# A change to a kernel

A Trainium2 kernel in raw Bass. Each change is traced through the code before it is run; then its result is given, and at the end why.

## The inputs

From the reference program:

~~~python
kernel_name = 'mk_adj_preln_d4_adj_r2_0abb9e'
~~~

The reference program's inputs, by name, type and shape:

~~~text
x: float32 [2048, 128]
adj: float32 [2048, 2048]
L0_gnn_W: float32 [128, 128]
L0_gnn_b: float32 [128]
L1_gnn_W1: float32 [64, 128]
L1_gnn_W2: float32 [64, 64]
L1_gnn_W3: float32 [64, 128]
L1_gnn_U1: float32 [2, 128, 128]
L1_gnn_U2: float32 [2, 128, 128]
L1_gnn_ln_g: float32 [128]
L1_gnn_ln_b: float32 [128]
L2_gnn_W: float32 [128, 128]
L3_gnn_weight: float32 [128, 128]
L3_gnn_bias: float32 [128]
~~~

## The kernel

This version passes the check below. Parts that the changes do not touch are left out, as marked.

~~~python
from contextlib import ExitStack, contextmanager
import numpy as np
import concourse.bass as bass
from concourse import mybir
ALU = mybir.AluOpType
ACT = mybir.ActivationFunctionType
AX = mybir.AxisListType
F32 = mybir.dt.float32
I32 = mybir.dt.int32
U8 = mybir.dt.uint8
P = 128
N = 2048
NT = N // P
DA = 64
BK = 512
G = BK // P
NB = NT // G
STEPS = 2
TOP_P = 0.9
LN_EPS = 1e-5
# ... lines 21 to 30 left out
UNIT = 2 * P
UNITS = N // UNIT
# ... lines 33 to 45 left out
W1T, W3T, W2T, U1T, U2T, L2WT, L3WT = 0, 1, 2, 3, 5, 7, 8
B0, LNG, LNB, B3 = 0, 1, 2, 3
class Steps:
    def __init__(self, eng, sem):
        self.eng, self.sem, self.base, self.n = eng, sem, 0, 0
    def put(self, ins):
        ins.then_inc(self.sem, 1)
        self.n += 1
    def wait(self, back=0):
        self.eng.wait_ge(self.sem, self.base + self.n - back)
# ... lines 56 to 58 left out
    def settle(self):
        self.eng.sem_inc(self.sem, 1)
        self.n += 1
    @contextmanager
    def loop(self, i, trips, each):
        at = self.base + self.n
        self.base, self.n = at + i * each, 0
        yield
        assert self.n == each, (self.n, each)
        self.base, self.n = at + trips * each, 0
def over(ap, shape):
    return ap.unsqueeze(2).to_broadcast(shape)
def gnn_kernel(nc, x, adj, W0, b0, W1, W2, W3, U1, U2, ln_g, ln_b, L2W, L3W, b3, out):
    x_rows = x.rearrange("(t p) c -> p t c", p=P)
    out_rows = out.rearrange("(t p) c -> p t c", p=P)
    adj_tiles = adj.rearrange("(t p) j -> p t j", p=P)
    keep_x1 = nc.dram_tensor("keep_x1", [N, P], F32).ap().rearrange("(t p) c -> p t c", p=P)
# ... lines 76 to 79 left out
    with ExitStack() as ctx:
        def sb(name, shape, dt=F32):
            return ctx.enter_context(nc.sbuf_tensor(name, shape, dt))
        def sem(name):
            return ctx.enter_context(nc.semaphore(name))
        AT = sb("AT", [P, UNITS, NT, UNIT])
        row = AT[:, :, :, :].rearrange("p u j c -> p (u j c)").rearrange("p (r n) -> p r n", n=N)
        EA = sb("EA", [P, G, N])
        EB = row[:, 0:G, :]
        K = sb("K", [P, NT, P])
        hr = sb("hr", [P, NT, P])
        R = sb("R", [P, NT, P])
        XT = sb("XT", [P, N])
        XR = XT[:, :].rearrange("p (t c) -> p t c", c=P)
        keys = K[0:DA, :, :].rearrange("p t c -> p (t c)")
        ST = [sb(f"ST{i}", [P, BK]) for i in range(2)]
        T = sb("T", [P, G, P])
        WT = sb("WT", [P, 9, P])
        BC = sb("BC", [P, 4, P])
        ident = sb("ident", [P, P])
# ... lines 100 to 116 left out
        xaT = row[:, 7, :]
# ... lines 118 to 125 left out
        nd = sb("nd", [P, NT])
        cs = sb("cs", [P, NT])
        es = sb("es", [P, NT])
        esc = sb("esc", [P, NT])
        Dn = sb("Dn", [P, NT])
# ... lines 131 to 133 left out
        sm = sb("sm", [P, 6, G])
        negmax = sb("negmax", [P, 2, G])
        mxv = sb("mxv", [P, 2])
        Z = sb("Z", [P, 2, G])
        ksum4 = sb("ksum4", [P, 4])
# ... lines 139 to 142 left out
        soft, num, den, pa, pb, ahead, seen8, after, f_old = [se[:, m, :] for m in range(9)]
# ... lines 144 to 165 left out
        h3_rows = [T, U[:, 3 * G:4 * G, :]]
        kept_pos = [U[:, G * (q + 1):G * (q + 2), :] for q in range(2)]
        hy = EA[:, 1, 2 * BK:2 * BK + 12 * NT].rearrange("p (m t) -> p m t", t=NT)
        sqj = EA[:, 3, 0:BK].rearrange("p (k c) -> p k c", c=P)
        hm = EA[:, 1, 2 * BK + 12 * NT:2 * BK + 13 * NT].bitcast(I32)
        PS = ctx.enter_context(nc.psum_tensor("PS", [P, 8, BK], F32))
        def bank(b):
            return PS[:, b, :]
        def halves(b):
# ... lines 175 to 191 stand in the diff
         af_out, out_ok, bc_dma, root_ok, z_summed, h3_sq, mx_sq, sure_steps,
         ksum_ok, mean_mm, mean_ok, lnz_ok, gap_ok, guess_steps, guess_ok,
         cs_ok, at_saved, un_half, un_st, un_t, un_row, un_pr, un_z, th_ok, sum_ok, roots_ok, fin_sq, bias_ok, h2_t, h2_st, hw_mm, x2_ok) = [sem(n) for n in names.split()]
# ... lines 195 to 200 stand in the diff
                    "act": (h_st, s_out, ps_st, mx_sb), "dve": (ps_row,)}
        def start_at_one(eng, name):
            for s in one_from[name]:
                eng.sem_inc(s, 1)
# ... lines 205 to 208 left out
        def natural(t):
            s = t % (2 * G)
            return EA[:, s, :] if s < G else EB[:, s - G, :]
# ... lines 212 to 217 stand in the diff
            return 2 * ((2 * G - 1) * (gi - gi // NB - 1) + G * m)
        block = ctx.enter_context(nc.Block())
        raw = hr
        small = [(W0s, W0), (BC[:, B0, :], b0.unsqueeze(0).to_broadcast([P, P])), (raw[0:DA, 0, :], W1),
                 (raw[0:DA, 1, :], W3), (raw[0:DA, 2, 0:DA], W2), (raw[:, 3, :], U1[0]), (raw[:, 4, :], U1[1]),
                 (raw[:, 5, :], U2[0]), (raw[:, 6, :], U2[1]), (raw[:, 7, :], L2W), (raw[:, 8, :], L3W)]
        def blk_tiles(i):
            return bass.ds(i * G, G)
        @block.sync
        def _(sp):
            for s in range(G):
# ... lines 229 to 239 stand in the diff
            sp.wait_ge(at_t, 4 * NT)
            sp.dma_start(EA[:, 3, :], deg_dram.rearrange("t p -> (t p)").unsqueeze(0).to_broadcast([P, N]))\
              .then_inc(deg_d2, 16)
# ... lines 243 to 251 stand in the diff
            for u in range(2 * UNITS + 1):
                if u < 2 * UNITS:
                    c = COLUMNS[u]
# ... lines 255 to 259 left out
                if 0 < u <= UNITS:
# ... lines 261 to 263 left out
                    sp.dma_start(keep_z[:, 2 * c:2 * c + 2, :], T[:, 2 * q:2 * q + 2, :]).then_inc(z_dma, 16)
            sp.wait_ge(z_dma, UNITS * 16)
            def back(u):
                sp.dma_start(AT[:, u, :, :], keep_at[:, u, :, :]).then_inc(at_back[u // 2], 16)
# ... lines 268 to 274 stand in the diff
            for t in range(G):
                if t == G - 1:
                    sp.wait_ge(z_summed, 1)
                natural_load(t)
            sp.wait_ge(sum_ok, sums_by(2 * NB - 1, 1) + 2 * (G - 1))
            for n, src in ((1, ln_g), (2, ln_b), (3, b3)):
                sp.dma_start(BC[:, n, :], src.unsqueeze(0).to_broadcast([P, P])).then_inc(bc_dma, 16)
# ... lines 282 to 361 left out
        def _(pe):
            def turn(dst, src):
                p = src.shape[0]
                return pe.transpose(dst, src, ident[0:p, 0:p])
            start_at_one(pe, "pe")
            pe.wait_ge(ident_ok, 1)
            with pe.Fori(0, NB) as i:
                for s in range(G):
                    t = i * G + s
                    pe.wait_ge(nat_in[s], 16 * (i + 1))
                    for b in range(4):
                        pe.wait_ge(at_out, 4 * t + b + 1)
                        for k in range(4):
                            j = 4 * b + k
                            tr = turn(bank(4 + b)[:, k * P:(k + 1) * P], EA[:, s, j * P:(j + 1) * P])
                        tr.then_inc(at_t, 1)
                    if s == 2:
                        pe.wait_ge(h_ready, i + 1)
                        pe.wait_ge(h_st, 1 + i)
                        for k in range(4):
                            tr = turn(bank(0)[:, k * P:(k + 1) * P], T[:, k, :])
                        tr.then_inc(h_t, 1)
                    if s == 3:
                        pe.wait_ge(h_st, 1 + i + 1)
                        pe.wait_ge(s_out, 1 + i)
                        pe.wait_ge(in_small, 16 * len(small))
                        for k in range(4):
                            mm = pe.matmul(bank(1)[:, k * P:(k + 1) * P], ST[0][:, k * P:(k + 1) * P], W0s,
                                           start=True, stop=True)
                        mm.then_inc(s_mm, 1)
            pe.wait_ge(at_out, 4 * NT + 4)
            turn(bank(4)[:, 0:DA], raw[0:DA, 0, :])
            turn(bank(4)[:, P:P + DA], raw[0:DA, 1, :])
            turn(bank(4)[0:DA, 2 * P:2 * P + DA], raw[0:DA, 2, 0:DA])
            turn(bank(4)[:, 3 * P:4 * P], raw[:, 3, :])
            for k in range(4):
                turn(bank(5)[:, k * P:(k + 1) * P], raw[:, 4 + k, :])
# ... lines 399 to 427 stand in the diff
                    pe.wait_ge(un_row, UNITS)
                if u > 0:
                    pe.wait_ge(un_st, u)
                    pe.wait_ge(un_row, min(u, UNITS))
                left = hr if p == 0 else Xf
                for j in range(NT):
                    if j % HALF == 0:
                        pe.wait_ge(slab_in[j // HALF], 16 * (u + 1))
                    mm = pe.matmul(bank(6)[:, 2 * P:4 * P], left[:, j, :], slab[:, j, :],
                                   start=(j == 0), stop=(j == NT - 1))
                    if j == HALF - 1:
                        mm.then_inc(un_half, 1)
# ... lines 440 to 443 left out
                mm.then_inc(un_half, 1)
            def unit_rows(u):
# ... lines 446 to 448 left out
                if p == 0:
                    for k in range(2):
                        tr = turn(bank(6)[:, (2 + k) * P:(3 + k) * P], st[:, k * P:(k + 1) * P])
                    tr.then_inc(un_t, 1)
                if u > 0:
                    pe.wait_ge(un_z, u)
                for k in range(2):
                    mm = pe.matmul(bank(7)[:, (2 + k) * P:(3 + k) * P], st[:, k * P:(k + 1) * P], WT[:, U1T + p, :],
# ... lines 457 to 465 stand in the diff
                    pe.wait_ge(s_out, 1 + NB)
                    pe.wait_ge(deg_s, 1)
# ... lines 468 to 473 stand in the diff
                src = XT if step == 0 else xaT
                gi = NB * step + g
                if gi - 1 in BOTH:
                    pe.wait_ge(exp_ok, G * gi)
                if gi > 0:
                    pe.wait_ge(q_out, gi)
                if gi > 2:
                    pe.wait_ge(z_ok, G * (gi if g == 0 else gi - 2))
                issued = units_by(NB * step + (1 if g == 3 else 0))
                if g == 2:
                    issued += min(G, UNITS_IN[NB * step])
                if issued > 0:
                    pe.wait_ge(un_z, issued)
                pe.matmul(bank(7)[0:DA, :], WT[:, W1T, 0:DA], src[:, g * BK:(g + 1) * BK], start=True, stop=True)\
                  .then_inc(t1_mm, 1)
                pe.wait_ge(t1_out, gi + 1)
                pe.matmul(bank(7)[0:DA, :], WT[0:DA, W2T, 0:DA], ST[0][0:DA, :], start=True, stop=True)\
                  .then_inc(q_mm, 1)
            def means(step, g):
                gi = NB * step + g
                pe.wait_ge(q_out, gi + 1)
                pe.wait_ge(ksum_ok, step + 1)
                if gi > 0:
                    pe.wait_ge(mean_ok, gi)
                for k in range(G):
# ... lines 499 to 504 stand in the diff
                if gi in BOTH:
                    used = G * gi + k - 1 if k > 1 else G * gi
                else:
                    used = G * gi + k
                if used > 0:
                    pe.wait_ge(exp_ok, used)
                if gi in BOTH and k == 1:
                    pe.wait_ge(mean_ok, gi + 1)
                for n in range(4):
                    mm = pe.matmul(bank(half(gi, k) + n), ST[1][0:DA, k * P:(k + 1) * P],
                                   keys[:, n * BK:(n + 1) * BK],
                                   start=True, stop=True)
                mm.then_inc(logits_ok, 1)
# ... lines 518 to 523 left out
            def result_turned(step, g, k):
# ... lines 525 to 530 left out
                src = xa_rows[:, G * g + k, :] if step == 0 else T[:, k, :]
                turn(bank(7)[:, 0:P], src).then_inc(ex_turned, 1)
            def projected(step, g, k):
                pe.wait_ge(exT_ok, G * (NB * step + g) + k + 1)
                aT = xaT[:, (G * g + k) * P:(G * g + k + 1) * P] if step == 0 else xa2T[:, k * P:(k + 1) * P]
                mm = pe.matmul(bank(7)[:, P:2 * P], aT, WT[:, U2T + step, :], start=True, stop=(step == 0))
# ... lines 537 to 539 left out
            def attend(step, g, k, between=None):
# ... lines 541 to 548 left out
                def turns(b):
# ... lines 550 to 554 left out
                    for n in range(4):
                        j = 4 * b + n
                        tr = turn(bank(4 + b % 2)[:, n * P:(n + 1) * P], cands[k][:, j * P:(j + 1) * P])
                    tr.then_inc(e_turned, 1)
                def mults(b):
# ... lines 560 to 563 left out
                    for n in range(4):
                        j = 4 * b + n
                        mm = pe.matmul(bank(6)[:, 0:P], stg[b % 2][:, n * P:(n + 1) * P], left[:, j, :],
# ... lines 567 to 581 left out
                mults(3)
                if k == G - 1:
# ... lines 584 to 603 stand in the diff
                for g in range(NB):
                    more = g < NB - 1
                    if g > 0 and more:
                        logits(step, g + 1, 1)
                    for k in range(G):
                        if g > 0:
                            attend(step, g - 1, k, (lambda: logits(step, g + 1, k + 1)) if more and 0 < k < G - 1 else None)
                        else:
                            if k > 0:
                                logits(step, 1, k)
# ... lines 614 to 625 left out
            def multiplied(t):
                here, count = natural_in(t)
                pe.wait_ge(here, count)
                pe.wait_ge(h2_ok, t // G + 1)
                for n in range(4):
                    mm = pe.matmul(bank(n), hr[:, t, :], natural(t)[:, n * BK:(n + 1) * BK],
# ... lines 632 to 655 left out
            def own_part(b):
                for k in range(4):
                    mm = pe.matmul(bank(b)[:, k * P:(k + 1) * P], XT[:, (b * G + k) * P:(b * G + k + 1) * P],
                                   WT[:, L2WT, :], start=True, stop=True)
                mm.then_inc(hw_mm, 1)
            def combined(i, part):
                q = i % 2
                if part == 0:
                    pe.wait_ge(ps_st, 1 + NB + i + 1)
                    pe.wait_ge(ps_row, 1 + NB + i)
                    for k in range(4):
                        tr = turn(bank(6)[:, k * P:(k + 1) * P], ST[q][:, k * P:(k + 1) * P])
                    tr.then_inc(ps_t, 1)
                elif part == 1:
                    pe.wait_ge(h3_ok, i + 1)
                    pe.wait_ge(x2_ok, NB)
                    for k in range(4):
                        tr = turn(bank(1)[:, k * P:(k + 1) * P], h3_rows[q][:, k, :])
                    tr.then_inc(h3_t, 1)
                else:
                    pe.wait_ge(h3_st, 1 + i)
                    pe.wait_ge(mx_sb, 1 + i)
                    for k in range(4):
                        mm = pe.matmul(bank(2)[:, k * P:(k + 1) * P], hs[:, k * P:(k + 1) * P], WT[:, L3WT, :],
                                       start=True, stop=True)
                    mm.then_inc(mx_mm, 1)
            PARTS = {1: 0, 11: 1, 14: 2}
            for i in range(NB):
                b = ORDER[i]
                pe.wait_ge(ps_st, 1 + NB + i - 1)
# ... lines 686 to 692 stand in the diff
                        own_part(ORDER[j // G])
                    if i > 0 and j in PARTS:
                        combined(i - 1, PARTS[j])
                mm.then_inc(ps_mm, 1)
            for part in range(3):
                combined(NB - 1, part)
            def last_rows(b):
                q = b % 2
                pe.wait_ge(ps_st, 1 + 2 * NB + b + 1)
                if b > 1:
                    pe.wait_ge(ps_row, 1 + 2 * NB + b - 1)
                    pe.wait_ge(fin_sq, G * (b - 1))
                for k in range(4):
                    tr = turn(bank(6 + q)[:, k * P:(k + 1) * P], ST[q][:, k * P:(k + 1) * P])
                tr.then_inc(ps_t, 1)
            for b in range(NB):
# ... lines 709 to 715 stand in the diff
                        last_rows(b - 1)
                mm.then_inc(ps_mm, 1)
            last_rows(NB - 1)
        @block.scalar
        def _(act):
            def settle():
                act.sem_inc(act_steps, 1)
            def copy(dst, src):
                return act.activation(dst, src, ACT.Copy)
            start_at_one(act, "act")
            act.preload_act_table_set("natural_log_exp_and_others")
# ... lines 727 to 735 stand in the diff
                        copy(AT[:, bass.ds(2 * i + s // 2, 1), 4 * b:4 * b + 4, s % 2 * P:s % 2 * P + P]
                             .rearrange("p u j c -> p (u j) c"), rows(4 + b)).then_inc(at_out, 1)
                    if s == 2:
                        act.wait_ge(h_t, 1 + i + 1)
                        act.wait_ge(s_mm, 1 + i)
                        copy(ST[0][:, :], bank(0)).then_inc(h_st, 1)
                    if s == 3:
                        act.wait_ge(s_mm, 1 + i + 1)
                        settle()
                        copy(R[:, blk_tiles(i), :], rows(1)).then_inc(s_out, 1)
            act.wait_ge(wt_t, 1)
            copy(WT[:, 0, 0:DA], bank(4)[:, 0:DA]).then_inc(wt_ok, 1)
            copy(WT[:, 1, 0:DA], bank(4)[:, P:P + DA]).then_inc(wt_ok, 1)
            copy(WT[0:DA, 2, 0:DA], bank(4)[0:DA, 2 * P:2 * P + DA]).then_inc(wt_ok, 1)
            copy(WT[:, 3, :], bank(4)[:, 3 * P:4 * P]).then_inc(wt_ok, 1)
            copy(WT[:, 4:8, :], rows(5)).then_inc(wt_ok, 1)
# ... lines 752 to 778 stand in the diff
                copy(ST[0][0:DA, :], bank(7)[0:DA, :]).then_inc(t1_out, 1)
                act.wait_ge(q_mm, gi + 1)
                copy(ST[1][0:DA, :], bank(7)[0:DA, :]).then_inc(q_out, 1)
            def unit_sums(u):
# ... lines 783 to 785 left out
                copy(unit_st[u % 2], bank(6)[:, 2 * P:4 * P]).then_inc(un_st, 1)
# ... lines 787 to 831 left out
            def sums_below(step, g, m, tiles):
# ... lines 833 to 838 left out
                for k in tiles:
                    for f, func in enumerate((ACT.Relu, ACT.Sign)):
                        if n > 1:
                            act.wait_ge(sum_ok, n - 1)
                        act.activation(act_junk[f], E[:, k, :], func, scale=-1.0, bias=th[:, k:k + 1],
                                       accum_out=below[:, f, k:k + 1]).then_inc(sum_ok, 1)
                        n += 1
            def attend(step, g, k, between=None):
                gi = NB * step + g
                def result_out(k):
                    c = G * gi + k
                    act.wait_ge(ex_turned, c + 1)
                    dst = xaT[:, (G * g + k) * P:(G * g + k + 1) * P] if step == 0 else xa2T[:, k * P:(k + 1) * P]
# ... lines 852 to 855 left out
                for b in range(4):
# ... lines 857 to 860 left out
                    copy(stg[b % 2], bank(4 + b % 2)).then_inc(e_copied, 1)
# ... lines 862 to 866 left out
                if step == 1 and g == 0 and k == 0:
                    act.wait_ge(z_dma, UNITS * 16)
                dst = xa_rows[:, G * g + k, :] if step == 0 else T[:, k, :]
                act.activation(dst, bank(6)[:, 0:P], ACT.Copy, scale=rS[:, g % 2, k:k + 1]).then_inc(ex_ok, 1)
# ... lines 871 to 883 stand in the diff
                queries(step, 1)
                u = sum(UNITS_IN[:NB * step])
                for g in range(NB):
                    last = sum(UNITS_IN[:NB * step + g + 1])
                    more = g < NB - 1
                    def unit_next():
                        nonlocal u
# ... lines 891 to 959 left out
            for b in range(NB):
# ... lines 961 to 967 left out
                for k in range(G):
                    act.activation(sqj[:, k, :], rows(6 + q)[:, k, :], ACT.Square,
                                   accum_out=sm[:, 0, k:k + 1]).then_inc(fin_sq, 1)
# ... lines 971 to 973 left out
        def _(dve):
            v = Steps(dve, dve_steps)
            GP = [P, G, P]
            def tt(o, x0, x1, op):
                return dve.tensor_tensor(o, x0, x1, op)
            def ts(o, x0, s1, op1, s2=None, op2=None):
                return dve.tensor_scalar(o, x0, s1, s2, op1, op2) if op2 is not None else \
                    dve.tensor_scalar(o, x0, s1, None, op1)
            def stt(o, x0, s, op0, x1, op1, **k):
# ... lines 983 to 1026 stand in the diff
            v(dve.reciprocal(ri[:, :], rs[:, :]))
# ... lines 1028 to 1069 stand in the diff
            more = [dve.alloc_register(f"more{i}") for i in range(4)]
            dve.reg_mov(rounds, 0)
            t_, lo, hi = new[:, 0, :], br[:, 0, :], br[:, 7, :]
            f_hi, weights = br[:, 5, :], br[:, 3:5, :]
            def twice(ap):
                return ap.unsqueeze(1).to_broadcast([P, 2, G])
# ... lines 1076 to 1082 left out
            def row_max(gi, k, odd=0):
                par, b = gi % 2, half(gi, odd)
                dve.wait_ge(logits_ok, G * gi + k + 1)
# ... lines 1086 to 1094 stand in the diff
                ts(mean, PS[:, 6, MEANS + G * par:MEANS + G * par + G], 1.0 / N, ALU.mult).then_inc(mean_ok, 1)
            def guess_gap(gi):
                par = gi % 2
                dve.wait_ge(mean_ok, gi + 1)
# ... lines 1099 to 1101 left out
                v(tt(gap, lnz, mean, ALU.subtract))
                v(ts(gap, gap, 1e-6, ALU.max, 30.0, ALU.min))
                tt(top_ln, gap, lnz, ALU.add).then_inc(gap_ok, 1)
            def guess_first(gi):
                q = guess_of[gi % 2]
                dve.wait_ge(exp_ok, G * gi + G)
# ... lines 1108 to 1141 left out
                def put(self, ins):
                    ins.then_inc(self.sem, 1)
                    self.n += 1
                def wait(self, back=0):
                    dve.wait_ge(self.sem, self.at + (self.n - back))
# ... lines 1147 to 1149 left out
                def settle(self):
                    dve.sem_inc(self.sem, 1)
                    self.n += 1
# ... lines 1153 to 1682 left out
~~~

## The check

Each version is built for the chip and then run in the instruction-level simulator with its race detector on. The run must end, and the outputs must be finite and agree with the reference within bounds. A version can fail by a data race, a semaphore race, a deadlock, NaN or inf, wrong values, a read of memory that it has not written, or a refusal by the build. The simulator fills memory that was never written with NaN and refuses most reads of bytes that still belong to an earlier tile. The race detector takes semaphore waits and drains, with what follows from them, as order. Queue order serves between TensorE's matmuls and transposes, except in the row-tile case below; on another engine it does not order a compute instruction's write after an earlier compute instruction's read, whatever the distance. It also counts as data races, when nothing orders them, two engines on one PSUM bank and 32-partition quadrant, reads included; two matmuls from different row tiles of one tiling mode into one bank and quadrant; and two Pool instructions in which different Q7 cores both read or both write the same 16 partitions, the cores being counted from each operand's start partition. A wait on an engine's compute instruction covers its earlier compute instructions. Most reads of SBUF or PSUM bytes last written under another tensor's name are refused, padding included.

## Change 1, to the kernel above

~~~diff
--- before.py
+++ after.py
@@ -175,17 +175,17 @@
             return PS[:, b, :].rearrange("p (a c) -> p a c", c=UNIT)
         def rows(b):
             return PS[:, b, :].rearrange("p (k c) -> p k c", c=P)
-        names = """in_x in_small ident_ok expo_ok wt_t wt_ok nat_sum at_t at_out pw_in pw_out h_ready h_t h_st
+        names = """in_x in_small ident_ok expo_ok wt_t wt_ok nat_sum nat_act at_t at_out pw_in pw_out h_ready h_t h_st
             s_mm s_out nd_ok deg_t deg_s deg_d1 deg_d2 y_ok ps_mm ps_st ps_t ps_u ps_row ps_z z_dma
-            sums x1_dma late_in dve_steps act_steps pool_steps k_mm k_out t1_mm t1_out q_mm q_out
+            sums x1_ok late_in dve_steps act_steps pool_steps k_mm k_out t1_mm t1_out q_mm q_out
             logits_ok negmax_ok exp_ok round_steps kept_ok e_turned e_copied ex_mm ex_ok
             ex_turned exT_ok z_mm z_ok m_mm h2_ok m_st m_t xc_ok xc_t xc_st xc_mm h3_ok h3_t h3_st
             mx_mm mx_sb af_in af_out out_ok bc_dma root_ok z_summed h3_sq mx_sq
             sure_steps ksum_ok mean_mm mean_ok lnz_ok gap_ok guess_steps guess_ok
             cs_ok at_saved un_half un_st un_t un_row un_pr un_z th_ok sum_ok roots_ok fin_sq bias_ok h2_t h2_st hw_mm x2_ok"""
-        (in_x, in_small, ident_ok, expo_ok, wt_t, wt_ok, nat_sum, at_t, at_out, pw_in, pw_out,
+        (in_x, in_small, ident_ok, expo_ok, wt_t, wt_ok, nat_sum, nat_act, at_t, at_out, pw_in, pw_out,
          h_ready, h_t, h_st, s_mm, s_out, nd_ok, deg_t, deg_s, deg_d1, deg_d2, y_ok, ps_mm, ps_st,
-         ps_t, ps_u, ps_row, ps_z, z_dma, sums, x1_dma, late_in, dve_steps, act_steps, pool_steps,
+         ps_t, ps_u, ps_row, ps_z, z_dma, sums, x1_ok, late_in, dve_steps, act_steps, pool_steps,
          k_mm, k_out, t1_mm, t1_out, q_mm, q_out, logits_ok, negmax_ok, exp_ok, round_steps,
          kept_ok, e_turned, e_copied, ex_mm, ex_ok, ex_turned, exT_ok, z_mm, z_ok,
          m_mm, h2_ok, m_st, m_t, xc_ok, xc_t, xc_st, xc_mm, h3_ok, h3_t, h3_st, mx_mm, mx_sb, af_in,
@@ -195,6 +195,7 @@
         slab_in = [sem(f"slab_in{i}") for i in range(2)]
         nat_in = [sem(f"nat_in{i}") for i in range(G)]
         nat_eb = [sem(f"nat_eb{i}") for i in range(G)]
+        x1_dma = [sem(f"x1_dma{i}") for i in range(NB)]
         at_back = [sem(f"at_back{i}") for i in range(NB)]
         out_done = [sem(f"out_done{i}") for i in range(2)]
         one_from = {"pe": (s_mm, h_t, ps_t, xc_mm, mx_mm, h3_t),
@@ -212,6 +213,11 @@
         def natural_in(t):
             s = t % (2 * G)
             return (nat_in[s], 16 * (NB + 1 + t // (2 * G))) if s < G else (nat_eb[s - G], 16 * (1 + t // (2 * G)))
+        def summed_by_act(t):
+            return t % (2 * G) == 2 * G - 1
+        def row_sum_done(t):
+            by_act = sum(summed_by_act(s) for s in range(t + 1))
+            return (nat_act, by_act) if summed_by_act(t) else (nat_sum, t + 1 - by_act)
         def half(gi, k):
             return 4 * (k % 2) if gi in BOTH else 0
         def sums_by(gi, m=0):
@@ -229,11 +235,11 @@
                 sp.dma_start(EA[:, s, :], adj_tiles[:, s, :]).then_inc(nat_in[s], 16)
                 if s == 0:
                     sp.dma_start(K[:, :, :], x_rows).then_inc(in_x, 16)
-            with sp.Fori(1, NB) as i:
-                for s in range(G):
-                    sp.wait_ge(at_t, (i * G + s - G + 1) * 4)
-                    sp.wait_ge(nat_sum, i * G + s - G + 1)
-                    sp.dma_start(EA[:, s, :], adj_tiles[:, bass.ds(i * G + s, 1), :]).then_inc(nat_in[s], 16)
+            for t in range(G, NT):
+                done, count = row_sum_done(t - G)
+                sp.wait_ge(at_t, 4 * (t - G + 1))
+                sp.wait_ge(done, count)
+                sp.dma_start(EA[:, t % G, :], adj_tiles[:, t, :]).then_inc(nat_in[t % G], 16)
             sp.wait_ge(deg_s, 1)
             sp.dma_start(deg_dram, ST[1][0:NT, 0:P]).then_inc(deg_d1, 16)
             sp.wait_ge(deg_d1, 16)
@@ -243,9 +249,9 @@
             sp.wait_ge(at_out, 4 * NT + 4)
             with sp.Fori(0, UNITS) as u:
                 sp.dma_start(keep_at[:, bass.ds(u, 1), :, :], AT[:, bass.ds(u, 1), :, :]).then_inc(at_saved, 16)
-            with sp.Fori(0, NB) as i:
-                sp.wait_ge(h_ready, NB + i + 1)
-                sp.dma_start(keep_x1[:, blk_tiles(i), :], K[:, blk_tiles(i), :]).then_inc(x1_dma, 16)
+            for b in range(NB):
+                sp.wait_ge(x1_ok, b + 1)
+                sp.dma_start(keep_x1[:, b * G:(b + 1) * G, :], K[:, b * G:(b + 1) * G, :]).then_inc(x1_dma[b], 16)
             sp.wait_ge(at_saved, 16 * UNITS)
             sp.wait_ge(cs_ok, 1)
             sp.wait_ge(ps_mm, NB)
@@ -268,7 +274,8 @@
             def natural_load(t):
                 sp.dma_start(natural(t), adj_tiles[:, t, :]).then_inc(natural_in(t)[0], 16)
             sp.wait_ge(exp_ok, 2 * NT)
-            sp.wait_ge(x1_dma, 16 * NB)
+            for b in range(NB):
+                sp.wait_ge(x1_dma[b], 16)
             sp.dma_start(K[:, :, :], keep_x1).then_inc(late_in, 16)
             sp.wait_ge(kept_ok, 2 * NB - 1)
             sp.dma_start(z1r, keep_z).then_inc(late_in, 16)
@@ -399,29 +406,14 @@
             turn(bank(6)[:, 0:P], raw[:, 8, :]).then_inc(wt_t, 1)
             pe.wait_ge(nd_ok, 1)
             turn(bank(2)[0:NT, 0:P], nd[:, :]).then_inc(deg_t, 1)
-            def passes(p, left, unit_diagonal):
-                def rows_out(b, q):
-                    pe.wait_ge(ps_st, 1 + NB * p + b + 1)
-                    pe.wait_ge(ps_row, 1 + NB * p + b)
-                    for k in range(4):
-                        tr = turn(bank(6)[:, k * P:(k + 1) * P], ST[q][:, k * P:(k + 1) * P])
-                    tr.then_inc(ps_t, 1)
-                for i in range(NB // 2):
-                    for q in range(2):
-                        b = 2 * i + q
-                        pe.wait_ge(ps_st, 1 + NB * p + 2 * i)
-                        for j in range(NT):
-                            mm = pe.matmul(halves(4 + q), left[:, j, :], AT[:, 2 * b:2 * b + 2, j, :],
-                                           start=(j == 0), stop=(j == NT - 1))
-                            if unit_diagonal and j == 0:
-                                for k in range(4):
-                                    pe.matmul(bank(4 + q)[:, k * P:(k + 1) * P],
-                                              left[:, 4 * b + k, :],
-                                              ident[:, :], start=False, stop=False)
-                            if q == 1 and j == 3:
-                                rows_out(2 * i, 0)
-                        mm.then_inc(ps_mm, 1)
-                    rows_out(2 * i + 1, 1)
+            def first_rows(b):
+                q = b % 2
+                pe.wait_ge(ps_st, 1 + b + 1)
+                if b > 0:
+                    pe.wait_ge(ps_row, 1 + b)
+                for k in range(4):
+                    tr = turn(bank(6)[:, k * P:(k + 1) * P], ST[q][:, k * P:(k + 1) * P])
+                tr.then_inc(ps_t, 1)
             def unit_sums(u):
                 p, c = u // UNITS, COLUMNS[u]
                 if u == UNITS:
@@ -457,9 +449,7 @@
                                    start=True, stop=True)
                 mm.then_inc(un_pr, 1)
             pe.wait_ge(wt_ok, 6)
-            pe.wait_ge(y_ok, 1)
-            passes(0, R, True)
-            for b in range(NB):
+            def hr_turned(b):
                 pe.wait_ge(h_ready, NB + b + 1)
                 if b == 0:
                     pe.wait_ge(h_st, 1 + NB)
@@ -468,6 +458,35 @@
                 for k in range(4):
                     tr = turn(bank(b)[:, k * P:(k + 1) * P], hr[:, 4 * b + k, :])
                 tr.then_inc(h_t, 1)
+            def keys_of(n):
+                pe.wait_ge(h_st, 1 + NB + n + 1)
+                pe.matmul(bank(n)[0:DA, :], WT[:, W3T, 0:DA], XT[:, n * BK:(n + 1) * BK],
+                          start=True, stop=True).then_inc(k_mm, 1)
+            def first_query():
+                pe.matmul(bank(7)[0:DA, :], WT[:, W1T, 0:DA], XT[:, 0:BK], start=True, stop=True).then_inc(t1_mm, 1)
+            def second_query():
+                pe.wait_ge(t1_out, 1)
+                pe.matmul(bank(7)[0:DA, :], WT[0:DA, W2T, 0:DA], ST[0][0:DA, :], start=True, stop=True)\
+                  .then_inc(q_mm, 1)
+            MEANWHILE = {3: lambda: first_rows(2), 4: lambda: hr_turned(0), 5: lambda: hr_turned(1),
+                         7: lambda: keys_of(0), 8: lambda: keys_of(1), 9: first_query}
+            for b in range(NB):
+                if b > 1:
+                    pe.wait_ge(ps_st, 1 + b - 1)
+                for j in range(NT):
+                    if b == 0 and j % G == 0:
+                        pe.wait_ge(y_ok, j // G + 1)
+                    mm = pe.matmul(halves(4 + b % 2), R[:, j, :], AT[:, 2 * b:2 * b + 2, j, :],
+                                   start=(j == 0), stop=(j == NT - 1))
+                    if 0 < b < NB - 1 and j == 3:
+                        first_rows(b - 1)
+                    if b == NB - 1 and j in MEANWHILE:
+                        MEANWHILE[j]()
+                mm.then_inc(ps_mm, 1)
+            hr_turned(2)
+            first_rows(NB - 1)
+            second_query()
+            keys_of(2)
             def units_by(gi):
                 return sum(UNITS_IN[:gi])
             def queries(step, g):
@@ -499,6 +518,9 @@
                     mm = pe.matmul(bank(6)[:, MEANS + G * (gi % 2) + k:MEANS + G * (gi % 2) + k + 1],
                                    ST[1][0:DA, k * P:(k + 1) * P], ksum[0:DA, :], start=True, stop=True)
                 mm.then_inc(mean_mm, 1)
+            def logit_part(k, n):
+                return pe.matmul(bank(4 * k + n), ST[1][0:DA, k * P:(k + 1) * P], keys[:, n * BK:(n + 1) * BK],
+                                 start=True, stop=True)
             def logits(step, g, k):
                 gi = NB * step + g
                 pe.wait_ge(q_out, gi + 1)
@@ -584,20 +606,34 @@
                     result_turned(step, g, k)
                     projected(step, g, k)
             for step in range(STEPS):
-                src = XT if step == 0 else xaT
-                for n in range(4):
-                    if step == 0:
-                        pe.wait_ge(h_st, 1 + NB + n + 1)
-                    elif n == 0:
-                        pe.wait_ge(exp_ok, NT)
-                        pe.wait_ge(exT_ok, NT)
-                    pe.matmul(bank(n)[0:DA, :], WT[:, W3T, 0:DA], src[:, n * BK:(n + 1) * BK],
-                              start=True, stop=True).then_inc(k_mm, 1)
-                queries(step, 0)
-                means(step, 0)
-                pe.wait_ge(k_out, 4 * (step + 1))
-                for k in range(G):
-                    logits(step, 0, k)
+                if step == 0:
+                    pe.wait_ge(q_out, 1)
+                    for n in range(3):
+                        pe.wait_ge(k_out, n + 1)
+                        logit_part(0, n)
+                        if n < 2:
+                            logit_part(1, n)
+                    hr_turned(3)
+                    keys_of(3)
+                    pe.wait_ge(k_out, 4)
+                    logit_part(0, 3).then_inc(logits_ok, 1)
+                    logit_part(1, 3)
+                    means(0, 0)
+                    pe.wait_ge(mean_ok, 1)
+                    logit_part(1, 2).then_inc(logits_ok, 1)
+                    for k in range(2, G):
+                        logits(0, 0, k)
+                else:
+                    pe.wait_ge(exp_ok, NT)
+                    pe.wait_ge(exT_ok, NT)
+                    for n in range(4):
+                        pe.matmul(bank(n)[0:DA, :], WT[:, W3T, 0:DA], xaT[:, n * BK:(n + 1) * BK],
+                                  start=True, stop=True).then_inc(k_mm, 1)
+                    queries(step, 0)
+                    means(step, 0)
+                    pe.wait_ge(k_out, 4 * (step + 1))
+                    for k in range(G):
+                        logits(step, 0, k)
                 queries(step, 1)
                 means(step, 1)
                 logits(step, 1, 0)
@@ -686,7 +722,7 @@
                 pe.wait_ge(at_back[b], 16 if b == 1 else 32)
                 for j in range(NT):
                     if i == 0 and j % G == 0:
-                        pe.wait_ge(y_ok, 2 + j // G)
+                        pe.wait_ge(y_ok, NB + 1 + j // G)
                     mm = pe.matmul(halves(4 + i % 2), R[:, j, :], AT[:, 2 * b:2 * b + 2, j, :],
                                    start=(j == 0), stop=(j == NT - 1))
                     if i == 0 and j % G == G - 1:
@@ -709,7 +745,7 @@
                 pe.wait_ge(ps_st, 1 + 2 * NB + b - 1)
                 for j in range(NT):
                     if j % G == 0:
-                        pe.wait_ge(y_ok, 2 + NB + j // G)
+                        pe.wait_ge(y_ok, 2 * NB + 1 + j // G)
                     mm = pe.matmul(halves(4 + b % 2), XR[:, j, :], AT[:, 2 * b:2 * b + 2, j, :],
                                    start=(j == 0), stop=(j == NT - 1))
                     if b > 0 and j == 3:
@@ -727,9 +763,16 @@
             for dst, src in small:
                 act.dma_start(dst, src).then_inc(in_small, 16)
             act.sem_inc(at_out, 4)
-            with act.Fori(0, NB) as i:
+            row_junk = ST[1][:, :].bitcast(U8)
+            for i in range(NB):
                 for s in range(G):
                     t = i * G + s
+                    if summed_by_act(t):
+                        done, count = row_sum_done(t)
+                        act.wait_ge(nat_in[s], 16 * (i + 1))
+                        if count > 1:
+                            act.wait_ge(done, count - 1)
+                        act.activation(row_junk, EA[:, s, :], ACT.Copy, accum_out=nd[:, t:t + 1]).then_inc(done, 1)
                     for b in range(4):
                         act.wait_ge(at_t, 4 * t + b + 1)
                         settle()
@@ -752,27 +795,45 @@
             copy(WT[:, 8, :], bank(6)[:, 0:P]).then_inc(wt_ok, 1)
             act.wait_ge(deg_t, 1)
             copy(ST[1][0:NT, 0:P], bank(2)[0:NT, 0:P]).then_inc(deg_s, 1)
-            def block_out(p, i, q, waits):
-                b = 2 * i + q
-                act.wait_ge(ps_mm, NB * p + b + 1)
-                for s, v in waits:
-                    act.wait_ge(s, 1 + v + 2 * i)
-                copy(ST[q][:, :], bank(4 + q)).then_inc(ps_st, 1)
-            act.wait_ge(deg_d1, 16)
-            with act.Fori(0, NB // 2) as i:
-                for n in range(8):
-                    j = 8 * i + n
-                    col = AT[:, :, bass.ds(j, 1), :].rearrange("p u j c -> p u (j c)")
-                    act.activation(EA[:, n % 2, :].rearrange("p (u c) -> p u c", c=UNIT), col, ACT.Copy, accum_out=cs[:, bass.ds(j, 1)])\
-                       .then_inc(sums, 1)
-                    if n % 2 == 1:
-                        act.wait_ge(sums, 8 * i + n + 1)
-                        settle()
-                for q in range(2):
-                    block_out(0, i, q, [(ps_t, 0)])
-            for b in range(NB):
+            def column_sums(j0, j1):
+                for j in range(j0, j1):
+                    if j > 1:
+                        act.wait_ge(sums, j - 1)
+                    act.activation(EA[:, j % 2, :].rearrange("p (u c) -> p u c", c=UNIT), AT[:, :, j, :], ACT.Copy,
+                                   accum_out=cs[:, j:j + 1]).then_inc(sums, 1)
+            def first_out(b):
+                act.wait_ge(ps_mm, b + 1)
+                act.wait_ge(ps_t, 1 + b - 1)
+                copy(ST[b % 2][:, :], bank(4 + b % 2)).then_inc(ps_st, 1)
+            def hr_turned(b):
                 act.wait_ge(h_t, 1 + NB + b + 1)
                 copy(XT[:, b * BK:(b + 1) * BK], bank(b)).then_inc(h_st, 1)
+            def keys_of(step, n):
+                act.wait_ge(k_mm, 4 * step + n + 1)
+                act.activation(keys[:, n * BK:(n + 1) * BK], bank(n)[0:DA, :], ACT.Copy,
+                               accum_out=ksum4[0:DA, n:n + 1]).then_inc(k_out, 1)
+            act.wait_ge(deg_d1, 16)
+            SUMS_BY = (0, 6, 11, 16)
+            for b in range(NB - 1):
+                column_sums(SUMS_BY[b], SUMS_BY[b + 1])
+                first_out(b)
+            hr_turned(0)
+            hr_turned(1)
+            for n in range(2):
+                act.wait_ge(x1_dma[n], 16)
+                keys_of(0, n)
+            act.wait_ge(t1_mm, 1)
+            copy(ST[0][0:DA, :], bank(7)[0:DA, :]).then_inc(t1_out, 1)
+            first_out(NB - 1)
+            hr_turned(2)
+            act.wait_ge(q_mm, 1)
+            copy(ST[1][0:DA, :], bank(7)[0:DA, :]).then_inc(q_out, 1)
+            for n in range(2, NB):
+                if n == 3:
+                    hr_turned(3)
+                act.wait_ge(x1_dma[n], 16)
+                keys_of(0, n)
+            act.wait_ge(sums, NT)
             def queries(step, g):
                 gi = NB * step + g
                 act.wait_ge(t1_mm, gi + 1)
@@ -871,13 +932,10 @@
                 if k == G - 1:
                     result_out(k)
             for step in range(STEPS):
-                if step == 0:
-                    act.wait_ge(x1_dma, 16 * NB)
-                for n in range(4):
-                    act.wait_ge(k_mm, 4 * step + n + 1)
-                    act.activation(keys[:, n * BK:(n + 1) * BK], bank(n)[0:DA, :], ACT.Copy,
-                                   accum_out=ksum4[0:DA, n:n + 1]).then_inc(k_out, 1)
-                queries(step, 0)
+                if step == 1:
+                    for n in range(4):
+                        keys_of(1, n)
+                    queries(step, 0)
                 for k in range(G):
                     exponential(step, 0, k)
                 guess(step, 0)
@@ -983,44 +1041,42 @@
                 return dve.scalar_tensor_tensor(out=o, in0=x0, scalar=s, in1=x1, op0=op0, op1=op1, **k)
             def total(o, x0, op=ALU.add):
                 return dve.tensor_reduce(o, x0, AX.X, op)
-            def centred(dst, src):
-                v.settle()
-                v(total(sm[:, 0, :], src))
-                v(ts(sm[:, 1, :], sm[:, 0, :], 1.0 / P, ALU.mult))
-                v(tt(dst, src, over(sm[:, 1, :], GP), ALU.subtract))
-            def variance(c, sq, q=0):
-                v(tt(sq, c, c, ALU.mult))
-                v(total(sm[:, 0, :], sq))
-                ts(sm[:, 2 + 2 * q, :], sm[:, 0, :], 1.0 / P, ALU.mult, LN_EPS, ALU.add).then_inc(pw_in, 1)
-            def scaled(c, count, q=0):
+            def squares(c, sq):
+                for k in range(G):
+                    v.put(stt(sq[:, k, :], c[:, k, :], 1.0, ALU.mult, c[:, k, :], ALU.mult,
+                              accum_out=sm[:, 0, k:k + 1]))
+                v.wait()
+                ts(sm[:, 2, :], sm[:, 0, :], 1.0 / P, ALU.mult, LN_EPS, ALU.add).then_inc(pw_in, 1)
+            def scaled(dst, c, count):
                 dve.wait_ge(pw_out, count)
-                v(tt(c, c, over(sm[:, 3 + 2 * q, :], GP), ALU.mult))
-            def normed(src, sq, count):
-                centred(T[:, :, :], src)
-                variance(T[:, :, :], sq)
-                scaled(T[:, :, :], count)
+                for k in range(G):
+                    v.put(ts(dst[:, k, :], c[:, k, :], sm[:, 3, k:k + 1], ALU.mult, 0.0, ALU.max))
+                v.wait()
+                dve.sem_inc(h_ready, 1)
             start_at_one(dve, "dve")
             v.put(dve.memset(ones[:, :], 1.0))
             v(dve.memset(fl[:, :], 0))
             dve.wait_ge(in_x, 16)
             dve.wait_ge(expo_ok, 2)
             sq_early = XT[:, BK:2 * BK].rearrange("p (k c) -> p k c", c=P)
-            with dve.Fori(0, NB) as i, v.loop(i, NB, 12):
+            for i in range(NB):
                 for s in range(G):
                     t = i * G + s
-                    dve.wait_ge(nat_in[s], 16 * (i + 1))
-                    v.settle()
-                    total(nd[:, bass.ds(t, 1)], EA[:, s, :]).then_inc(nat_sum, 1)
+                    if not summed_by_act(t):
+                        dve.wait_ge(nat_in[s], 16 * (i + 1))
+                        total(nd[:, t:t + 1], EA[:, s, :]).then_inc(nat_sum, 1)
                     if s == 0:
                         dve.wait_ge(h_t, 1 + i)
-                        centred(T[:, :, :], K[:, blk_tiles(i), :])
+                        xb = K[:, i * G:(i + 1) * G, :]
+                        v(total(sm[:, 0, :], xb))
+                        v(ts(sm[:, 1, :], sm[:, 0, :], 1.0 / P, ALU.mult))
+                        v(tt(T[:, :, :], xb, over(sm[:, 1, :], GP), ALU.subtract))
                     if s == 1:
-                        variance(T[:, :, :], sq_early)
+                        squares(T, sq_early)
                     if s == 2:
-                        scaled(T[:, :, :], i + 1)
-                        v(ts(T[:, :, :], T[:, :, :], 0.0, ALU.max))
-                        dve.sem_inc(h_ready, 1)
-            dve.wait_ge(nat_sum, NT)
+                        scaled(T, T, i + 1)
+            for done, count in (row_sum_done(NT - 2), row_sum_done(NT - 1)):
+                dve.wait_ge(done, count)
             dve.sem_inc(nd_ok, 1)
             v(ts(rs[:, :], nd[:, :], 1.0, ALU.add))
             dve.sem_inc(pw_in, 2)
@@ -1028,42 +1084,53 @@
             n = NB + 2
             dve.wait_ge(pw_out, n - 1)
             dve.wait_ge(s_out, 1 + NB)
-            tt(R[:, :, :], R[:, :, :], over(Dn[:, :], [P, NT, P]), ALU.mult).then_inc(y_ok, 1)
+            for b in range(NB):
+                Rb = R[:, b * G:(b + 1) * G, :]
+                tt(Rb, Rb, over(Dn[:, b * G:(b + 1) * G], GP), ALU.mult).then_inc(y_ok, 1)
+            dve.wait_ge(s_mm, 1 + NB)
+            dve.wait_ge(y_ok, NB)
+            v(tt(XR, R[:, :, :], over(Dn[:, :], [P, NT, P]), ALU.mult))
+            v(tt(XR, XR, BC[:, B0, :].unsqueeze(1).to_broadcast([P, NT, P]), ALU.add))
+            dve.wait_ge(wt_ok, 6)
+            v(tt(WT[:, L2WT, :], WT[:, L2WT, :], ident[:, :], ALU.add))
+            v(ts(WT[:, L2WT, :], WT[:, L2WT, :], 0.45, ALU.mult))
             dve.wait_ge(deg_d2, 16)
             dve.wait_ge(at_out, 4 * NT + 4)
-            dve.wait_ge(s_mm, 1 + NB)
             sq_mid = EA[:, 2, 0:BK].rearrange("p (k c) -> p k c", c=P)
             junk0 = EA[:, 2, BK:2 * BK].bitcast(U8).rearrange("p (u c) -> p u c", c=UNIT)
             degrees = EA[:, 3, :].rearrange("p (u c) -> p u c", c=UNIT)
-            def edges(j):
-                col = AT[:, :, bass.ds(j, 1), :].rearrange("p u j c -> p u (j c)")
-                v(stt(junk0, col, 1.0, ALU.mult, degrees, ALU.mult, accum_out=es[:, bass.ds(j, 1)]))
-            EARLY = 4
-            with dve.Fori(0, EARLY) as j, v.loop(j, EARLY, 1):
-                edges(j)
-            with dve.Fori(0, NB) as i, v.loop(i, NB, 12):
-                edges(EARLY + i)
-                dve.wait_ge(ps_t, 1 + i + 1)
-                dve.wait_ge(h_t, 1 + NB)
-                v(tt(T[:, :, :], rows(6), over(Dn[:, blk_tiles(i)], GP), ALU.mult))
+            def edges(j0, j1):
+                for j in range(j0, j1):
+                    v(stt(junk0, AT[:, :, j, :], 1.0, ALU.mult, degrees, ALU.mult, accum_out=es[:, j:j + 1]))
+            EDGES_BY = (4, 7, 10, 12, 13)
+            edges(0, EDGES_BY[0])
+            dve.wait_ge(h_t, 1 + NB)
+            for b in range(NB):
+                xb = K[:, b * G:(b + 1) * G, :]
+                dve.wait_ge(ps_t, 1 + b + 1)
+                for k in range(G):
+                    t = b * G + k
+                    v.put(stt(T[:, k, :], rows(6)[:, k, :], Dn[:, t:t + 1], ALU.mult, XR[:, t, :], ALU.add))
+                v.wait()
                 dve.sem_inc(ps_row, 1)
-                v(tt(T[:, :, :], T[:, :, :], BC[:, 0, :].unsqueeze(1).to_broadcast(GP), ALU.add))
-                xb = K[:, blk_tiles(i), :]
-                v(stt(xb, T[:, :, :], 0.0, ALU.max, xb, ALU.add))
-                normed(xb, sq_mid, n + 1 + i)
-                v(ts(hr[:, blk_tiles(i), :], T[:, :, :], 0.0, ALU.max))
-                dve.sem_inc(h_ready, 1)
+                for k in range(G):
+                    v.put(stt(xb[:, k, :], T[:, k, :], 0.0, ALU.max, xb[:, k, :], ALU.add,
+                              accum_out=sm[:, 0, k:k + 1]))
+                v.wait()
+                dve.sem_inc(x1_ok, 1)
+                v(ts(sm[:, 1, :], sm[:, 0, :], 1.0 / P, ALU.mult))
+                v(tt(T[:, :, :], xb, over(sm[:, 1, :], GP), ALU.subtract))
+                squares(T, sq_mid)
+                scaled(hr[:, b * G:(b + 1) * G, :], T, n + 1 + b)
+                edges(EDGES_BY[b], EDGES_BY[b + 1])
             n += NB
-            with dve.Fori(EARLY + NB, NT) as j, v.loop(j - (EARLY + NB), NT - EARLY - NB, 1):
-                edges(j)
-            dve.wait_ge(wt_ok, 6)
-            v(tt(WT[:, L2WT, :], WT[:, L2WT, :], ident[:, :], ALU.add))
-            v(ts(WT[:, L2WT, :], WT[:, L2WT, :], 0.45, ALU.mult))
-            dve.wait_ge(sums, NT)
-            v(dve.reciprocal(es[:, :], es[:, :]))
-            dve.sem_inc(cs_ok, 1)
-            tt(cs[:, :], cs[:, :], es[:, :], ALU.mult).then_inc(pw_in, 1)
-            n += 1
+            def edge_degrees():
+                nonlocal n
+                dve.wait_ge(sums, NT)
+                v(dve.reciprocal(es[:, :], es[:, :]))
+                dve.sem_inc(cs_ok, 1)
+                tt(cs[:, :], cs[:, :], es[:, :], ALU.mult).then_inc(pw_in, 1)
+                n += 1
             rounds = dve.alloc_register("rounds")
             sures = dve.alloc_register("sures")
             dve.reg_mov(sures, 0)
@@ -1086,9 +1153,14 @@
                 v(dve.tensor_reduce(mxv[:, odd:odd + 1], PS[:, b:b + 4, :], AX.XY, ALU.max))
                 ts(negmax[:, par, bass.ds(k, 1)], mxv[:, odd:odd + 1], -1.0, ALU.mult).then_inc(negmax_ok, 1)
             def row_maxima(gi):
-                with dve.Fori(0, G // 2) as i, v.loop(i, G // 2, 2):
-                    for q in range(2):
-                        row_max(gi, 2 * i + q, q)
+                for k in range(G):
+                    row_max(gi, k, k % 2)
+                    if gi == 0 and k == 1:
+                        edges(EDGES_BY[NB], NT - 1)
+                    if gi == 0 and k == 2:
+                        edges(NT - 1, NT)
+                if gi == 0:
+                    edge_degrees()
             def logit_mean(gi):
                 par = gi % 2
                 dve.wait_ge(mean_mm, gi + 1)
~~~

### Trace

1. Hunks in order.
   - Names: `nat_act`, `x1_ok` and the per-block list `x1_dma` are added.
   - Helpers: `summed_by_act` and `row_sum_done` are added.
   - SP: adjacency loads are unrolled over EA slots 0..3. x1 saves go per block on `x1_dma[b]`, and the later reload waits on all four.
   - PE: `passes` is replaced by a static loop with `first_rows`, `hr_turned`, `keys_of` and early queries. Step 0 logits of group 0 go through `logit_part` for k=0 and k=1. The `y_ok` counts shift.
   - ACT: it sums two adjacency rows into ST[1]. Column sums, block outputs and keys are reordered.
   - DVE: `squares` is new and `scaled` is rewritten, XR holds R*Dn + b0, `y_ok` is raised four times, and `edges` is split by `EDGES_BY`, its last calls inside `row_maxima`.

2. Row sums. `summed_by_act` holds for t=7 and t=15. t=0 gives (nat_sum,1), t=7 (nat_act,1), t=8 (nat_sum,8), t=14 (nat_sum,14), t=15 (nat_act,2). The load of t=4 waits `at_t` 16/4*1 = 4 and nat_sum 1. The load of t=11 waits at_t 32 and nat_act 1, so slot 3 is free of its ACT reader. DVE waits for 14 and 2 before `nd_ok`. All counts are reached.

3. Does the junk row collide in ST[1]? `ST[1][:, :].bitcast(U8)` is 2048 bytes, one per element. t=15 waits nat_act 1. The degree copy into ST[1] comes after `deg_t`, which follows `nd_ok`, which follows nat_act 2. ST[0] alone serves the h phase. No collision.

4. R and XR. DVE raises `y_ok` to 4, and PE waits 1, 2, 3, 4 at j=0, 4, 8, 12 of block 0. Later waits become 5 + j//4 and 9 + j//4, consistent with three more increments. BC row B0 is read after `s_mm` 5, and PE passed `in_small` before raising s_mm. The removed identity matmul returns as `XR` added after scaling by Dn: Dn*sum + Dn*R + b0. XT is shared with `sq_early`, whose writers were waited for.

5. PE banks in the first pass. Block 0 uses bank 4, block 1 bank 5. Block 2 waits ps_st 2, block 3 waits ps_st 3, so ACT has copied the old contents. `first_rows(1)` waits ps_row 2, `first_rows(2)` 3, `first_rows(3)` 4, which guards bank 6. ACT `first_out(2)` waits ps_t 2, so ST[0] has been turned; `first_out(3)` waits ps_t 3.

6. Can the interleaving deadlock? PE at b=3, j=7 waits h_st 6. ACT reaches `hr_turned(0)` after `first_out(2)`, which needs ps_mm 3 and ps_t 2, both past. DVE block 1 needs ps_t 3, raised by `first_rows(1)` in PE block 2. `hr_turned(2)` needs DVE block 2, fed by `first_rows(2)` at j=3. `second_query` waits t1_out, which ACT raises before `first_out(3)`. No cycle appears.

7. XT and K reuse. ACT writes XT block b after h_t, behind h_ready NB+b+1, which DVE raises after it has read XR block b. `keys_of(0, n)` overwrites K block n after `x1_dma[n]` 16 and after k_mm, itself behind h_st, h_t and h_ready. DVE's last read of xb comes before h_ready. Ordered.

8. Queries. `first_query` writes bank 7, whose earlier readers are behind at_out 68. ACT overwrites ST[0] after t1_mm, which follows `first_rows(2)` on PE. It overwrites ST[1] after q_mm, which follows `first_rows(3)`. Safe.

9. Early logits. `logit_part(0, n)` goes to bank n after k_out n+1. Parts (1,0) and (1,1) go to banks 4 and 5, copied out before q_out 1. Part (1,2) goes to bank 6 after mean_ok 1, and part (1,3) to bank 7 after q_out. Clean.

10. DVE arithmetic. `squares` writes disjoint slices and waits before reading `sm[:, 0]`. The next write of that row lies behind pw_out. `scaled` takes a [P,1] scalar and immediate 0.0, legal on VectorE. T is written after h_t 5. `sq_mid` lies in EA slot 2 and is finished before any logits of the last block exist.

11. Moved edges. `EDGES_BY` ends at 13, so j=13, 14, 15 remain. `row_maxima(0)` runs `edges(13, 15)` after k=1 and `edges(15, 16)` after k=2. Each call executes `stt(junk0, AT[:, :, j, :], 1.0, ALU.mult, degrees, ...)`, with `junk0 = EA[:, 2, BK:2 * BK].bitcast(U8)` and `degrees` in `EA[:, 3, :]`. What does ACT do with EA at that time?

12. ACT runs `exponential(0, 0, k)` for k=0..3. Its body is left out, but `sums_below` reads the result as `E[:, k, :]`, and EA and EB are the two four-row buffers. With E as EA for the first group, k=2 writes EA row 2. Release of the k=2 exponential is `negmax_ok` 3, which `row_max(0, 2, 0)` raises before the call for j=15.

13. Trips by hand. k=0 and k=1: ACT writes rows 0 and 1, and DVE runs j=13, 14 with scratch in row 2, all before the k=2 negmax. k=2: DVE raises negmax_ok to 3, ACT may start writing EA[:, 2, 0:2048], and DVE starts j=15, writing bytes of EA[:, 2, 512:1024]. Nothing printed makes ACT wait for that edges step, nor DVE for the exponential. k=3: negmax_ok 4 follows j=15, so `degrees` in row 3 is safe. Row 2 alone is exposed.

14. Could another order cover it? `sums` 16 concerns ACT's own column sums, and `cs_ok` is raised after k=3. The exponential's body is untouched by the diff and formerly ran with all edges finished before the first row maximum, so it had no need of such a wait. If E were EB instead, the exponentials would overwrite AT units 0 and 1, which the same edges still read, so an overlap would remain, though with k=1, whose row 1 holds j=8 to 15 of unit 0. The Trainium skill's architecture page says engines run in parallel and synchronize only through semaphores.

15. Weighing. Semaphore counts, banks and the pass interleaving close. The unordered pair is DVE's U8 scratch write for j=15 and ACT's k=2 exponential in EA row 2. It may also spoil exponentials, but the race detector would report the access first. The uncertainty left is the unprinted exponential body. A data race is the forecast.

Verdict before the run: it fails with a data race (chance of passing: 14 in 100).

### Result

The version failed with a data race.

~~~text
RaceCondition: Single-core race (core 0)
WRITE(EA) without proper synchronization with prior op WRITE(EA) which is DVE instruction #174, but this WRITE is only synchronized with DVE instructions through #173.
Prior Instruction I-5247 : DVE TensorScalarPtr out=[dt.uint8@EA_set+18432:[[32768, 128], [1, 2048]], dt.float32@es_set+15:[[16, 128], [1, 1]]] in=[dt.float32@AT_set+3840:[[32768, 128], [4096, 8], [1, 256]], 1, dt.float32@EA_set+6144:[[8192, 128], [1, 2048]]] op0=AluOpType.mult reverse0=False op1=AluOpType.mult reverse1=False apply_transpose=False is_tensor_scalar_addr=False is_scalar_tensor_tensor=True is_tensor_tensor_scan=False negate_second_output=False  update:S[dve_steps]++1
Current Instruction I-3724 : ACT Activation wait:S[negmax_ok]>=3 out=[dt.float32@EA_set+4096:[[8192, 128], [1, 2048]], dt.float32@Z_set+2:[[8, 128], [1, 1]]] in=[dt.float32@PS_set:[[4096, 128], [1, 2048]], dt.float32@negmax_set+2:[[8, 128], [1, 1]], 1, 0] func=ActivationFunctionType.Exp  update:S[exp_ok]++1
~~~

## Trying a fix

Step 13 found it: I-5247, DVE #174, is `edges(NT - 1, NT)` (es+15); I-3724 is the k=2 exponential, whose `negmax_ok` 3 covers DVE only through #173. The repair must put j=15 before that increment; issuing it with j=13 and 14 needs no new semaphore.

~~~diff
--- before.py
+++ after.py
@@ -1157,7 +1157,5 @@
                     row_max(gi, k, k % 2)
                     if gi == 0 and k == 1:
-                        edges(EDGES_BY[NB], NT - 1)
-                    if gi == 0 and k == 2:
-                        edges(NT - 1, NT)
+                        edges(EDGES_BY[NB], NT)
                 if gi == 0:
                     edge_degrees()
~~~

All three remaining edges calls now precede `row_max(0, 2, 0)`, so ACT's wait for `negmax_ok` 3 covers the last scratch write in EA row 2. Exponentials k=0 and k=1 likely touch only rows 0 and 1. No semaphore count changes, and the moved call waits for nothing from PE or ACT. A later fault hidden by the first race, in left-out lines, is the main risk. Chance of passing: 85 in 100.

The patched version passed the check.

The pass confirms that ordering j=15 ahead of `negmax_ok` 3 cures the race; the patched version was not run on a chip. The forecast's "All three remaining edges calls" is wrong: `edges(EDGES_BY[NB], NT)` is one call with three steps. Its rows for k=0 and k=1 were a guess at left-out lines. Its "must" is too strict: a wait in ACT for the j=15 step before the k=2 exponential, or scratch outside the rows that the exponentials write, would also remove this race. Given up is the split that let j=15 overlap the k=2 exponential; j=13 to 15 stay inside `row_maxima`.

## Why change 1 failed

The deciding rule is in the check: a wait on an engine's compute instruction covers that engine's earlier compute instructions, and so nothing issued after it. Scratch output counts as a write like any other. In the kernel before change 1, every edges step finished before the first row maximum, so any `negmax_ok` count covered them all.

On a chip the U8 scratch could overwrite exponentials that are read later; not run.

The trace in hindsight. Steps 11 to 13 decided it, and the message shows exactly the pair that they named. Step 12 rested on the left-out exponential body, taking E as EA for group 0 and the release as `negmax_ok` 3; the message settles both. Step 14 argued by inference that the unseen body had no wait for the j=15 step, which the message also confirms. Step 13's "all before the k=2 negmax" holds for j=13 and 14 but claims too much for ACT: with two sets of banks for group 0, `logits` for k=2 waits for `exp_ok` 1 only, so the k=1 exponential is not ordered before that negmax. Step 1 is wrong that ACT sums two adjacency rows into ST[1]: the row sums of tiles 7 and 15 go to `nd`, and ST[1] takes only the unused elementwise output. Neither slip touches the deciding pair. The patched version showed no second fault.

To carry over. When work is moved between the steps of a producer loop, compare all that it reads and writes, scratch output included, with what each semaphore count raised before it releases on the other engine. Where a write of either side overlaps, some other wait must order the two.
